# Layer norm, causal attention on token groups and gated expert feed-forward

A Trainium2 kernel in raw Bass for eight cores, and a series of changes to it. Each change is traced through the code, then its result is given.

The kernel takes 4096 rows as 32 tiles of 128 and normalizes each tile. Every tile passes through shared and expert feed-forward units, and tiles 12 to 15 and 28 to 31 also pass through attention. One generator, `steps()`, fixes the order of the work, and each engine's block walks it and emits only its own part. Normalized tiles reach the matmuls through PE transposes copied out by ScalarE, counted in `a_tr`, or for tiles from 16 on through DMA transposes counted in `d_xt`. `GU_NO` and `TR_NO` number the units and transposes in step order, so waits on `p_gu`, `v_h` and `a_tr` can name exact counts. On the tensor engine the dictionary `free` records, per PSUM bank, which count shows that the bank has been emptied.

## The inputs

The reference program's inputs, by name, type and shape, before any split over the cores:

~~~text
L0_attn_x: float32 [4, 8192, 1024]
L0_attn_w_in: float32 [3072, 1024]
L0_attn_b_in: float32 [3072]
L0_attn_w_out: float32 [1024, 1024]
L0_attn_b_out: float32 [1024]
L0_ffn_w1: float32 [8, 1024, 128]
L0_ffn_w2: float32 [8, 1024, 128]
L0_ffn_w3: float32 [8, 128, 1024]
L0_ffn_ws1: float32 [1024, 256]
L0_ffn_ws2: float32 [1024, 256]
L0_ffn_ws3: float32 [256, 1024]
L0_ffn_wr: float32 [1024, 8]
~~~

## The kernel

This version passes the check below. Parts that the changes do not touch are left out, as marked.

~~~python
import contextlib
import numpy as np
import concourse.bass as bass
import concourse.mybir as mybir
from concourse.bass_utils import run_bass_kernel_spmd
F32 = mybir.dt.float32
BF16 = mybir.dt.bfloat16
AF = mybir.ActivationFunctionType
ALU = mybir.AluOpType
AX = mybir.AxisListType.X
f32 = np.float32
P = 128
C = 1024
CI = 8
E = 8
NQ = 4
NB = 10
EPS = f32(1e-5)
NEG = -1.0e9
TINY = 2.0e-38
GROUPS = ((0, 1), (0, 2), (0, 3), (0, 0), (1, 1), (1, 2), (1, 3), (1, 0))
NTILE = 32
ATT0 = (12, 28)
UNITS = ("s0", "s1", 0, 1, 2, 3)
NRES = 3
NPB = 6
NWQK = 2
BATCH = [(n,) for n in range(8)] + [(n, n + 1) for n in range(8, 16, 2)] + [(n,) for n in range(16, NTILE)]
BATCH_OF = {n: k for k, b in enumerate(BATCH) for n in b}
def shared_steps(g):
    for n in range(4 * g, 4 * g + 4):
        yield ("gu", n, "s0")
    yield ("rank", g)
    for n in range(4 * g, 4 * g + 4):
        yield ("gu", n, "s1")
        if n == 4 * g:
            yield ("gate", g)
def attention_steps(seg, fill):
    for hp in range(8):
        yield ("score", seg, hp, 0)
        if hp < 7:
            yield ("q", seg, hp + 1)
        yield ("pnorm", seg, hp, 0)
        yield ("score", seg, hp, 1)
        if hp < 7:
            yield ("k", seg, hp + 1)
        yield ("pnorm", seg, hp, 1)
        yield ("score", seg, hp, 2)
        if 2 <= hp <= 5:
            yield ("v", seg, 1, hp - 2)
        yield ("down", fill + hp, 0)
        yield ("pnorm", seg, hp, 2)
        yield ("score", seg, hp, 3)
        yield ("down", fill + hp, 1)
        if hp >= 1:
            yield ("av", seg, hp - 1)
        yield ("pnorm", seg, hp, 3)
def first_steps():
    early = {3: [(0, "s0"), (1, "s0")], 4: [(2, "s0"), (3, "s0")], 5: [(0, "s1")], 6: [(1, "s1")]}
    for n in range(8):
        yield ("ln_stat", n)
        yield ("ln_sd", n)
        if n > 0:
            yield ("xt", n - 1)
        yield ("ln_norm", n)
        for piece in early.get(n - 1, ()):
            yield ("gu_mm", *piece)
    yield ("xt", 7)
    for n in range(4):
        yield ("gu_out", n, "s0")
    yield ("gu_out", 0, "s1")
    yield ("gu_out", 1, "s1")
    yield ("rank", 0)
    yield ("gu", 2, "s1")
    yield ("gu", 3, "s1")
    yield ("gate", 0)
    for n in range(4, 8):
        yield ("gu", n, "s0")
        if n < 7:
            yield ("ht", n - 4, "s1")
    yield ("rank", 1)
    units = [("gu", n, "s1") for n in range(4, 8)]
    units += [("gu", n, u) for u in (0, 1) for n in range(8)]
    units += [("gu", n, "s0") for n in range(8, 12)] + [("gu", n, "s1") for n in range(8, 12)]
    units += [("gu", n, u) for u in (0, 1) for n in range(8, 12)]
    units += [("gu", n, u) for u in (2, 3) for n in range(12)]
    after = {
        0: [("ht", 3, "s1"), ("gate", 1)],
        9: [("ln_stat", BATCH_OF[8])], 11: [("ln_sd", BATCH_OF[8])], 12: [("ln_norm", BATCH_OF[8]), ("ln_stat", BATCH_OF[10])],
        14: [("xt", 8), ("ln_sd", BATCH_OF[10])], 15: [("xt", 9), ("ln_norm", BATCH_OF[10])],
        18: [("xt", 10)], 19: [("xt", 11)],
        23: [("rank", 2)], 24: [("gate", 2)],
        37: [("ln_stat", BATCH_OF[12])], 39: [("ln_sd", BATCH_OF[12])], 40: [("ln_norm", BATCH_OF[12])],
        43: [("xt", 12)], 44: [("xt", 13), ("ln_stat", BATCH_OF[14])], 46: [("ln_sd", BATCH_OF[14])],
        47: [("ln_norm", BATCH_OF[14])], 50: [("xt", 14)], 51: [("xt", 15)],
    }
    waiting = []
    for m, (_, n, u) in enumerate(units):
        yield ("gu", n, u)
        if waiting and waiting[0][0] <= m - 4:
            yield ("ht", *waiting.pop(0)[1])
        if by_pe(n, u):
            waiting.append((m, (n, u)))
        yield from after.get(m, ())
        if m in (54, 55, 56, 57):
            yield ("v", 0, 0, m - 54)
def steps():
    yield from first_steps()
    for n in range(4):
        if n == 3:
            yield ("q", 0, 0)
            yield ("k", 0, 0)
        if n < 2:
            yield ("ln_stat", BATCH_OF[16 + n])
        yield ("down", n, 0)
        yield ("down", n, 1)
        if n < 2:
            yield ("ln_sd", BATCH_OF[16 + n])
            yield ("ln_norm", BATCH_OF[16 + n])
    yield from attention_steps(0, 4)
    for g in range(3, 7):
        yield from shared_steps(g)
        if g == 3:
            yield ("av", 0, 7)
        for n in range(4 * g, 4 * g + 4):
            for u in range(4):
                yield ("gu", n, u)
                if n < 26 and u < 3:
                    yield (("ln_stat", "ln_sd", "ln_norm")[u], BATCH_OF[n + 6])
            if g in (4, 5):
                yield ("down", n - 4, 0)
                yield ("down", n - 4, 1)
            if n == 19:
                yield ("wqk", 8)
            if n == 21:
                yield ("wqk", 9)
            if n == 23:
                yield ("wv", 2)
            if n == 26:
                for kc in range(NQ):
                    yield ("v", 1, 0, kc)
                yield ("q", 1, 0)
                yield ("k", 1, 0)
    yield from attention_steps(1, 20)
    yield from shared_steps(7)
    yield ("av", 1, 7)
    for n in range(28, 32):
        for u in range(4):
            yield ("gu", n, u)
    for n in range(28, 32):
        yield ("down", n, 0)
        yield ("down", n, 1)
def by_pe(n, u):
    return n < 12 and u in ("s1", 0, 1)
GU_NO = {}
TR_NO = {}
for _st, *_at in steps():
    if _st in ("gu", "gu_mm"):
        GU_NO[tuple(_at)] = len(GU_NO)
    elif _st in ("xt", "ht"):
        TR_NO[(_st, *_at)] = len(TR_NO)
NHS = 4
NHE = 8
H_AT = {}
for _n, _u in GU_NO:
    if _u == "s1":
        H_AT[(_n, _u)] = ("p" if 4 <= _n < 8 else "s", _n % NHS)
    elif _u != "s0":
        H_AT[(_n, _u)] = ("e", sum(k[0] == "e" for k in H_AT.values()) % NHE)
for _n in range(NTILE):
    H_AT[(_n, "s0")] = H_AT[(_n, "s1")]
H_DONE = {}
_sent = {}
for _n, _u in GU_NO:
    if _u == "s0":
        continue
    if by_pe(_n, _u):
        H_DONE[(_n, _u)] = ("pe", TR_NO[("ht", _n, _u)] + 1)
        continue
    if _n >= 12 and _u in (0, 1, 2):
        continue
    _at = H_AT[(_n, 0 if _n >= 12 and _u == 3 else _u)]
    _sent[_at] = _sent.get(_at, 0) + 1
    H_DONE[(_n, _u)] = ("dma", _at, _sent[_at])
    if _n >= 12 and _u == 3:
        for _k in range(3):
            H_DONE[(_n, _k)] = H_DONE[(_n, 3)]
H_BEFORE = {}
_last = {}
for _n, _u in GU_NO:
    if _u == "s1":
        continue
    _k = (_n, "s1") if _u == "s0" else (_n, _u)
    H_BEFORE[(_n, _u)] = _last.get(H_AT[_k])
    _last[H_AT[_k]] = _k
E_BANK = {}
# ... lines 197 to 203 left out
H_SENT = {}
for _a in ATT0:
    for (_n, _u), (_how, *_done) in H_DONE.items():
        if _n < _a and _how == "dma":
            H_SENT[(_a, _done[0])] = max(_done[1], H_SENT.get((_a, _done[0]), 0))
def p_sent(slot, seg):
    return len(range(slot, 32 * (seg + 1), NPB))
GU_LAST = {n: max(GU_NO[(n, u)] for u in UNITS) for n in range(NTILE)}
def build_nc():
    nc = bass.Bass("TRN2", target_bir_lowering=False)
    dx = nc.dram_tensor("x", [4096, C], F32, kind="ExternalInput").ap()
    dout = nc.dram_tensor("out", [4096, C], F32, kind="ExternalOutput").ap()
    dwqk = nc.dram_tensor("wqk", [8, 2, P, 4, 256], F32, kind="ExternalInput").ap()
    dwv = nc.dram_tensor("wv", [2, 4, P, 2, 512], F32, kind="ExternalInput").ap()
    dwo = nc.dram_tensor("wo", [CI, P, C], F32, kind="ExternalInput").ap()
    dbqk = nc.dram_tensor("bqk", [P, 16], F32, kind="ExternalInput").ap()
    dbv = nc.dram_tensor("bv", [P, 8], F32, kind="ExternalInput").ap()
    dbo = nc.dram_tensor("bo", [1, C], F32, kind="ExternalInput").ap()
    dwgu = nc.dram_tensor("wgu", [4, 4, P, 2, 512], F32, kind="ExternalInput").ap()
    dwsh = nc.dram_tensor("wsh", [4, P, 2, 520], F32, kind="ExternalInput").ap()
    dw3 = nc.dram_tensor("w3", [NB, P, C], F32, kind="ExternalInput").ap()
    xv = dx.rearrange("(s q p r) c -> s r q p c", s=2, q=NQ, p=P, r=4)
    ov = dout.rearrange("(s q p r) c -> s r q p c", s=2, q=NQ, p=P, r=4)
    ctx = contextlib.ExitStack()
    with ctx:
        A = ctx.enter_context
        Wgu = A(nc.sbuf_tensor("Wgu", [P, 4, CI, 512], BF16))
        Wsh = A(nc.sbuf_tensor("Wsh", [P, CI, 520], BF16))
        W3 = A(nc.sbuf_tensor("W3", [P, NB, C], BF16))
        Wo = A(nc.sbuf_tensor("Wo", [P, CI, C], BF16))
        Wqk = A(nc.sbuf_tensor("Wqk", [P, NWQK, CI, 256], BF16))
        Wv = A(nc.sbuf_tensor("Wv", [P, CI, 512], BF16))
        bqk = A(nc.sbuf_tensor("bqk_sb", [P, 16], F32))
        bv = A(nc.sbuf_tensor("bv_sb", [P, 8], F32))
        bo = A(nc.sbuf_tensor("bo_sb", [P, C], F32))
        ident = A(nc.sbuf_tensor("ident", [P, P], BF16))
        cmask = A(nc.sbuf_tensor("cmask", [P, P], BF16))
        tie = A(nc.sbuf_tensor("tie", [P, E, E], F32))
        XF = A(nc.sbuf_tensor("XF", [P, 2, C], F32))
        xn_tm = A(nc.sbuf_tensor("xn_tm", [P, 2, C], BF16))
        XN = A(nc.sbuf_tensor("XN", [P, 8, CI, P], BF16))
        bns = A(nc.sbuf_tensor("bns", [P, 2, 2, 6], F32))
        mv = A(nc.sbuf_tensor("mv", [P, 4, 2], F32))
        sd = A(nc.sbuf_tensor("sd", [P, 4], F32))
        rs = A(nc.sbuf_tensor("rs", [P, 4], F32))
        zc = A(nc.sbuf_tensor("zc", [P, NQ, E], F32))
        zm = A(nc.sbuf_tensor("zm", [P, NQ], F32))
        zy = A(nc.sbuf_tensor("zy", [P, NQ, E], F32))
        zt = A(nc.sbuf_tensor("zt", [P, NQ, E], F32))
        zd = A(nc.sbuf_tensor("zd", [P, NQ, E, E], F32))
        rank = A(nc.sbuf_tensor("rank", [P, NQ, E], F32))
        zq = A(nc.sbuf_tensor("zq", [P, NQ, E], F32))
        zw = A(nc.sbuf_tensor("zw", [P, NQ, E], F32))
        zs = A(nc.sbuf_tensor("zs", [P, NQ], F32))
        gate = A(nc.sbuf_tensor("gate", [P, 16, E], F32))
        sil = A(nc.sbuf_tensor("sil", [P, 4, 256], BF16))
        hss = A(nc.sbuf_tensor("hss", [P, NHS, 256], BF16))
        hse = A(nc.sbuf_tensor("hse", [P, NHE, 256], BF16))
        HT = A(nc.sbuf_tensor("HT", [P, 8, NB, P], BF16))
        res = A(nc.sbuf_tensor("res", [P, NRES, C], F32))
        Qs = A(nc.sbuf_tensor("Qs", [P, 2, 512], BF16))
        Ks = A(nc.sbuf_tensor("Ks", [P, 2, 512], BF16))
        Vs = A(nc.sbuf_tensor("Vs", [P, NQ, C], BF16))
        Pb = A(nc.sbuf_tensor("Pb", [P, 3, NQ, 2, P], BF16))
        PT = A(nc.sbuf_tensor("PT", [P, 2, 12, 256], BF16))
        OFM = A(nc.sbuf_tensor("OFM", [P, CI, 512], BF16))
        nmx = A(nc.sbuf_tensor("nmx", [P, 4, 2], F32))
        zz = A(nc.sbuf_tensor("zz", [P, 4, 2], F32))
        rz = A(nc.sbuf_tensor("rz", [P, 4, 2], F32))
        PS = A(nc.psum_tensor("PS", [P, 8, 512], F32))
        XFalt = Wqk[:, :, :, :].rearrange("p s c k -> p (s c k)").bitcast(F32)
        PTflat = PT[:, :, :, :].rearrange("p s b q -> p (s b q)")
        XFalt2 = Wv[:, :, :].rearrange("p c k -> p (c k)").bitcast(F32)
        def xf(n):
            if 4 <= n < 8:
                return XFalt2[:, C * (n - 4):C * (n - 3)] if n < 6 else res[:, n - 6, :]
            k = n % 4 if n < 16 else n % 2
            return XF[:, k, :] if k < 2 else XFalt[:, C * (k - 2):C * (k - 1)]
        def xn_at(n):
            if 4 <= n < 12:
                k = n - 4
                place = (OFM[:, 2 * k:2 * k + 2, :].rearrange("p a t -> p (a t)") if k < 4 else
                         Pb[:, k - 3].rearrange("p c h k -> p (c h k)") if k < 6 else
                         (Qs, Ks)[k - 6][:, :, :].rearrange("p a t -> p (a t)"))
                return place.rearrange("p (c t) -> p c t", c=CI)
            return XN[:, n % 8, :, :]
        def ht_at(n):
            if n < 4:
                return PTflat[:, 1280 * n:1280 * (n + 1)].rearrange("p (b t) -> p b t", b=NB)
            return HT[:, (n - 4) % 8, :, :]
        def h_at(n, u):
            kind, k = H_AT[(n, u)]
            return {"s": hss, "e": hse, "p": Pb[:, 0].rearrange("p c h k -> p c (h k)")}[kind][:, k, :]
        def pb_at(slot):
            if slot < 3:
                return Pb[:, slot]
            h = hss[:, :, :] if slot == 5 else hse[:, 4 * (slot - 3):4 * (slot - 2), :]
            return h.rearrange("p c (h k) -> p c h k", h=2)
        def h_block(u):
            return 8 if u == "s1" else 2 * u
        def ps_bf16(b):
            return PS[:, b, :].bitcast(BF16).rearrange("p (b t) -> p b t", t=P)
        def x_of(n):
            s, r = GROUPS[n // 4]
            return xv[s, r, n % 4]
        def o_of(n):
            s, r = GROUPS[n // 4]
            return ov[s, r, n % 4]
        def sem(name):
            return A(nc.semaphore(name))
        d_x0 = [sem(f"d_x0{i}") for i in range(8)]
        d_x = [sem(f"d_x{i}") for i in range(4)]
        d_xt = [sem(f"d_xt{i}") for i in range(2)]
        d_h = {("s", i): sem(f"d_hs{i}") for i in range(NHS)}
        d_h.update({("e", i): sem(f"d_he{i}") for i in range(NHE)})
# ... lines 319 to 324 left out
        d_w3 = sem("d_w3")
        d_wo = sem("d_wo")
        d_wqk = [sem(f"d_wqk{i}") for i in range(NWQK)]
        d_wv = sem("d_wv")
        g_const = sem("g_const")
        g_bo = sem("g_bo")
        p_gu = sem("p_gu")
        p_dn = sem("p_dn")
        p_q = sem("p_q")
        p_k = sem("p_k")
        p_v = sem("p_v")
        p_sc = sem("p_sc")
        p_av = sem("p_av")
        p_tr = sem("p_tr")
        v_st = sem("v_st")
        v_mv = sem("v_mv")
        v_rs = sem("v_rs")
        v_xn = sem("v_xn")
        v_zc = sem("v_zc")
        v_z = sem("v_z")
        v_zg = sem("v_zg")
        v_h = sem("v_h")
        v_add = sem("v_add")
        v_q = sem("v_q")
        v_mx = sem("v_mx")
        v_rz = sem("v_rz")
        v_pn = sem("v_pn")
        a_sd = sem("a_sd")
        a_sil = sem("a_sil")
        a_t = sem("a_t")
        a_k = sem("a_k")
        a_v = sem("a_v")
        a_exp = sem("a_exp")
        a_av = sem("a_av")
        a_tr = sem("a_tr")
        def wait_x(eng, n):
            if n < 8:
                eng.wait_ge(d_x0[n], 16)
            elif n < 16:
                eng.wait_ge(d_x[n % 4], 16 * (n // 4 - 1))
            else:
                eng.wait_ge(d_x[n % 2], 16 * (2 + (n - 16) // 2 + 1))
        with nc.Block() as block:
            @block.sync
            def _(sy):
                for n in range(8):
                    sy.dma_start(out=xf(n), in_=x_of(n)).then_inc(d_x0[n], 16)
                for st, *at in steps():
                    if st == "ln_norm":
                        for n in BATCH[at[0]]:
                            if n < 16:
                                continue
                            sy.wait_ge(v_xn, n + 1)
                            sy.wait_ge(p_gu, GU_LAST[n - 16 if n < 20 else n - 8] + 1)
                            sy.dma_start_transpose(out=xn_at(n), in_=xn_tm[:, n % 2, :]).then_inc(d_xt[n % 2], 16)
                    elif st == "gu":
                        n, u = at
                        if u == "s0" or by_pe(n, u):
                            continue
                        if n < 12:
# ... lines 385 to 417 left out
            def _(gp):
                gp.dma_start(out=Wsh[:].rearrange("p (a b) k -> p a b k", a=4),
                             in_=dwsh.rearrange("a p b k -> p a b k")).then_inc(d_wsh, 16)
                def load_wgu(u):
                    gp.dma_start(out=Wgu[:, u].rearrange("p (a b) k -> p a b k", a=4),
                                 in_=dwgu[u].rearrange("a p b k -> p a b k")).then_inc(d_wgu[u], 16)
# ... lines 424 to 427 left out
                gp.affine_select(
                    ident[:], ident[:], pattern=[[1, P]], compare_op=ALU.is_equal,
                    fill=0.0, base=0, channel_multiplier=-1).then_inc(g_const, 1)
                gp.wait_ge(g_const, 2)
                gp.affine_select(
                    cmask[:], cmask[:], pattern=[[-1, P]], compare_op=ALU.is_ge,
                    fill=NEG, base=0, channel_multiplier=1).then_inc(g_const, 1)
                gp.wait_ge(g_const, 3)
                gp.affine_select(
                    tie[:], tie[:], pattern=[[1, E], [-1, E]], compare_op=ALU.is_ge,
                    fill=TINY, base=-1, channel_multiplier=0).then_inc(g_const, 1)
                def load_wqk(n):
                    if n >= NWQK:
                        gp.wait_ge(p_k, n - NWQK + 1)
                    gp.dma_start(out=Wqk[:, n % NWQK].rearrange("p (a b) k -> p a b k", a=2),
                                 in_=dwqk[n % 8].rearrange("a p b k -> p a b k")).then_inc(d_wqk[n % NWQK], 16)
                def load_wv(i):
                    if i > 0:
                        gp.wait_ge(p_v, 4 * i)
                    gp.dma_start(out=Wv[:].rearrange("p (a b) k -> p a b k", a=4),
                                 in_=dwv[i % 2].rearrange("a p b k -> p a b k")).then_inc(d_wv, 16)
                def load_x(n):
                    gp.dma_start(out=xf(n), in_=x_of(n)).then_inc(d_x[n % 4 if n < 16 else n % 2], 16)
                def load_res(m):
                    if m >= NRES:
                        gp.wait_ge(d_out[m % NRES], 16 * (m // NRES))
                    gp.dma_start(out=res[:, m % NRES, :], in_=x_of(m)).then_inc(d_res[m % NRES], 16)
# ... lines 455 to 461 left out
                load_wgu(2)
                gp.dma_start(out=bqk[:], in_=dbqk).then_inc(d_bias, 16)
                gp.dma_start(out=bv[:], in_=dbv).then_inc(d_bias, 16)
                gp.dma_start(out=bo[:], in_=dbo.broadcast_to([P, C])).then_inc(d_bias, 16)
                load_wgu(3)
                gp.wait_ge(v_xn, 8)
                for m in range(NRES):
                    load_res(m)
                gp.dma_start(out=W3[:], in_=dw3.rearrange("b p c -> p b c")).then_inc(d_w3, 16)
                load_wv(0)
                for st, *at in steps():
                    if st == "ln_norm":
                        for n in BATCH[at[0]]:
                            k = n + 4 if n < 14 else n + 2
                            if n < 8 or n in (14, 15) or k >= NTILE:
                                continue
                            gp.wait_ge(v_xn, n + 1)
                            load_x(k)
                        if at[0] == BATCH_OF[10]:
                            gp.dma_start(out=Wo[:], in_=dwo.rearrange("k p c -> p k c")).then_inc(d_wo, 16)
                        if at[0] == BATCH_OF[14]:
                            gp.wait_ge(v_xn, 16)
                            load_wqk(0)
                            load_wqk(1)
                    elif st == "wqk":
                        load_wqk(*at)
                    elif st == "wv":
                        load_wv(*at)
                    elif st == "k":
                        seg, hp = at
                        n = 8 * seg + hp
                        if n + NWQK < 16 and n + NWQK not in (8, 9):
                            load_wqk(n + NWQK)
                    elif st == "v":
                        seg, half, kc = at
                        i = 2 * seg + half
                        if kc == 3 and i in (0, 2):
                            load_wv(i + 1)
                    elif st == "down" and at[1] == 1:
                        m = at[0]
                        if m + 1 in range(12, 16) or m + 1 in range(28, 32):
# ... lines 503 to 508 left out
                        if 0 < m < NTILE - 2:
                            load_res(m + 2)
            @block.tensor
            def _(t_):
                free = {}
                def bank_wait(*banks):
                    for b in banks:
                        if b in free:
                            t_.wait_ge(*free[b])
                def wait_attended(seg):
                    if seg == 0:
                        t_.wait_ge(a_tr, TR_NO[("xt", 15)] + 1)
                    else:
                        for a in (30, 31):
                            t_.wait_ge(d_xt[a % 2], 16 * ((a - 16) // 2 + 1))
                for st, *at in steps():
                    if st in ("gu", "gu_mm"):
                        n, u = at
                        i = GU_NO[(n, u)]
                        b = 2 + i % 6
                        if u == "s0":
                            if n < 16:
                                t_.wait_ge(a_tr, TR_NO[("xt", n)] + 1)
                            else:
                                t_.wait_ge(d_xt[n % 2], 16 * ((n - 16) // 2 + 1))
                            t_.wait_ge(d_wsh, 16)
                            w, k0, nk = Wsh, 0, 264
# ... lines 536 to 541 left out
                        xn = xn_at(n)
                        for ci in range(CI):
                            ins = t_.matmul(PS[:, b, 0:nk], xn[:, ci, :], w[:, ci, k0:k0 + nk],
                                            start=(ci == 0), stop=(ci == CI - 1))
                        ins.then_inc(p_gu, 1)
                        free[b] = (v_h, i + 1)
                    elif st == "xt":
                        (n,) = at
                        i = TR_NO[("xt", n)]
                        b = i % 2
                        if n == 0:
                            t_.wait_ge(g_const, 6)
                        t_.wait_ge(v_xn, n + 1)
                        bank_wait(b)
                        for ci in range(CI):
                            ins = t_.transpose(ps_bf16(b)[:, ci, :], xn_tm[:, n % 2, P * ci:P * (ci + 1)], ident[:])
                        ins.then_inc(p_tr, 1)
                        free[b] = (a_tr, i + 1)
                    elif st == "ht":
                        n, u = at
                        i = TR_NO[("ht", n, u)]
                        b = i % 2
                        t_.wait_ge(v_h, GU_NO[(n, u)] + 1)
# ... lines 565 to 567 left out
                        ins.then_inc(p_tr, 1)
                        free[b] = (a_tr, i + 1)
                    elif st == "down":
                        m, h = at
                        ht = ht_at(m)
                        attended = m - 12 if 12 <= m < 16 else m - 28
                        if h == 0:
                            for how, *done in sorted({H_DONE[(m, u)] for u in UNITS[1:]}, key=str):
                                if how == "pe":
                                    t_.wait_ge(a_tr, done[0])
                                else:
                                    t_.wait_ge(d_h[done[0]], 16 * done[1])
                            if m == 0:
                                t_.wait_ge(d_w3, 16)
                            if m in ATT0:
                                t_.wait_ge(d_wo, 16)
                                t_.wait_ge(a_av, 8 if m == 12 else 16)
                        cols = slice(512 * h, 512 * (h + 1))
                        bank_wait(h)
                        for k in range(NB):
                            ins = t_.matmul(PS[:, h, :], ht[:, k, :], W3[:, k, cols], start=(k == 0),
                                            stop=(k == NB - 1 and not 0 <= attended < 4))
                        if 0 <= attended < 4:
                            for k in range(CI):
                                ins = t_.matmul(PS[:, h, :], OFM[:, k, 128 * attended:128 * (attended + 1)],
                                                Wo[:, k, cols], start=False, stop=(k == CI - 1))
                        ins.then_inc(p_dn, 1)
                        free[h] = (v_add, 2 * m + h + 1)
                    elif st in ("q", "k"):
                        seg, hp = at
                        n = 8 * seg + hp
                        k = 0 if st == "q" else 1
                        s0 = ATT0[seg] % 8
                        if st == "q" and hp == 0:
                            wait_attended(seg)
                        t_.wait_ge(d_wqk[n % NWQK], 16 * (n // NWQK + 1))
                        b = E_BANK[(st, n)]
                        bank_wait(b)
                        for ci in range(CI):
                            ins = t_.matmul(PS[:, b, :], Wqk[:, n % NWQK, ci, 128 * k:128 * (k + 1)],
                                            XN[:, s0:s0 + 4, ci, :], start=(ci == 0), stop=(ci == CI - 1))
                        ins.then_inc((p_q, p_k)[k], 1)
                        free[b] = ((v_q, a_k)[k], n + 1)
                    elif st == "v":
                        seg, half, kc = at
                        i = 8 * seg + 4 * half + kc
                        b = E_BANK[("v", i)]
                        t_.wait_ge(d_wv, 16 * (2 * seg + half + 1))
                        if half == 0 and kc == 0:
                            wait_attended(seg)
                        bank_wait(b)
                        for ci in range(CI):
                            ins = t_.matmul(PS[:, b, :], XN[:, ATT0[seg] % 8 + kc, ci, :], Wv[:, ci, :],
                                            start=(ci == 0), stop=(ci == CI - 1))
                        ins.then_inc(p_v, 1)
                        free[b] = (a_v, i + 1)
                    elif st == "score":
                        seg, hp, j = at
                        n = 8 * seg + hp
# ... lines 627 to 633 left out
                        for h in range(2):
                            hd = slice(64 * h, 64 * (h + 1))
                            t_.matmul(PS[:, b + h, 0:w], Qs[hd, n % 2, 128 * j:128 * (j + 1)], Ks[hd, n % 2, 0:w],
                                      start=True, stop=False)
                        for h in range(2):
# ... lines 639 to 642 left out
                    elif st == "av":
# ... lines 644 to 650 left out
                        bank_wait(b)
                        for half in range(2):
                            nc_ = 2 * (half + 1)
                            for c in range(nc_):
                                q0 = 128 if c == nc_ - 1 else 0
                                for h in range(2):
                                    ins = t_.matmul(
                                        PS[64 * h:64 * (h + 1), b, 256 * half + q0:256 * (half + 1)],
                                        Vs[:, c, 128 * hp + 64 * h:128 * hp + 64 * (h + 1)],
                                        PT[:, n % 2, 4 * half + 2 * c + h, q0:256],
                                        start=(c == 0), stop=(c == nc_ - 1))
                        ins.then_inc(p_av, 1)
                        free[b] = (a_av, n + 1)
            @block.vector
            def _(v):
                for st, *at in steps():
# ... lines 667 to 676 left out
                    elif st == "ln_norm":
# ... lines 678 to 682 left out
                        for n in BATCH[k]:
                            c = n % 4
                            if 2 <= n < 18:
                                v.wait_ge(p_tr, TR_NO[("xt", n - 2)] + 1)
                            elif n >= 18:
                                v.wait_ge(d_xt[n % 2], 16 * ((n - 16) // 2))
                            v.tensor_scalar(
                                out=xn_tm[:, n % 2, :], in0=xf(n), scalar1=mv[:, c, 0:1], scalar2=rs[:, c:c + 1],
                                op0=ALU.subtract, op1=ALU.mult).then_inc(v_xn, 1)
                    elif st == "rank":
# ... lines 693 to 695 left out
                        v.wait_ge(v_zc, 4 * g + 4)
                        v.tensor_reduce(zm[:], zc[:], axis=AX, op=ALU.max).then_inc(v_z, 1)
                        v.tensor_tensor(zd[:], zc[:, :, None, :].broadcast_to([P, NQ, E, E]),
                                        zc[:, :, :, None].broadcast_to([P, NQ, E, E]), op=ALU.subtract).then_inc(v_z, 1)
                        v.wait_ge(v_z, 5 * g + 1)
                        v.tensor_tensor(zy[:], zc[:], zm[:, :, None].broadcast_to([P, NQ, E]),
# ... lines 702 to 797 left out
            def _(s):
                for st, *at in steps():
                    if st == "ln_sd":
# ... lines 801 to 803 left out
                        if BATCH[k][0] >= 4:
                            s.wait_ge(v_rs, BATCH_OF[BATCH[k][-1] - 4] + 1)
                        s.activation(out=sd[:, n0:n0 + nn], in_=mv[:, n0:n0 + nn, 1], func=AF.Sqrt, bias=EPS).then_inc(a_sd, 1)
                    elif st in ("gu", "gu_out"):
# ... lines 808 to 810 left out
                        nk = 128 if u in ("s0", "s1") else 256
                        s.wait_ge(p_gu, i + 1)
                        if i >= 4:
                            s.wait_ge(v_h, i - 3)
# ... lines 815 to 821 left out
                    elif st == "xt":
                        (n,) = at
                        i = TR_NO[("xt", n)]
                        s.wait_ge(p_tr, i + 1)
                        s.activation(out=xn_at(n), in_=ps_bf16(i % 2), func=AF.Identity).then_inc(a_tr, 1)
                    elif st == "ht":
                        n, u = at
# ... lines 829 to 831 left out
                        s.activation(out=ht_at(n)[:, k:k + 2, :], in_=ps_bf16(i % 2)[:, 0:2, :],
                                     func=AF.Identity).then_inc(a_tr, 1)
                    elif st == "k":
                        seg, hp = at
# ... lines 836 to 844 left out
                    elif st == "v":
# ... lines 846 to 848 left out
                        if seg == 1 and kc == 0:
                            s.wait_ge(p_av, 4 if half == 0 else 8)
                        s.activation(out=Vs[:, kc, 512 * half:512 * (half + 1)], in_=PS[:, E_BANK[("v", i)], :],
                                     func=AF.Identity).then_inc(a_v, 1)
                    elif st == "score":
# ... lines 854 to 859 left out
                        if i % 32 < NPB and i % NPB >= 3:
                            for k in range(4):
                                place = ("s", k) if i % NPB == 5 else ("e", 4 * (i % NPB - 3) + k)
                                if (ATT0[seg], place) in H_SENT:
                                    s.wait_ge(d_h[place], 16 * H_SENT[(ATT0[seg], place)])
                        for h in range(2):
                            s.activation(out=pb_at(i % NPB)[:, 0:j + 1, h, :],
# ... lines 867 to 887 left out
    def by_runs(a, w):
        return np.ascontiguousarray(w.reshape(a, CI // a, P, -1).transpose(0, 2, 1, 3))
# ... lines 890 to 916 left out
~~~

## The check

Each version is built for the chip and then run in the instruction-level simulator with its race detector on. The run must end, and the outputs must be finite and agree with the reference within bounds. A version can fail by a data race (a PSUM bank conflict among them), a semaphore race, a deadlock, NaN or inf, wrong values, a read of memory that it has not written, or a refusal by the build. The simulator fills memory that was never written with NaN and refuses most reads of bytes that still belong to an earlier tile.

## Change 1, to the kernel above

~~~diff
--- before.py
+++ after.py
@@ -613,8 +613,6 @@
                         i = 8 * seg + 4 * half + kc
                         b = E_BANK[("v", i)]
                         t_.wait_ge(d_wv, 16 * (2 * seg + half + 1))
-                        if half == 0 and kc == 0:
-                            wait_attended(seg)
                         bank_wait(b)
                         for ci in range(CI):
                             ins = t_.matmul(PS[:, b, :], XN[:, ATT0[seg] % 8 + kc, ci, :], Wv[:, ci, :],
~~~

The change removes the call to `wait_attended(seg)` that the tensor engine made before the first "v" matmul of each segment, and keeps the call in the "q" branch. Two things are to be checked: whether segment 0's "v" matmuls read `XN` only after the `a_tr` increments for tiles 12 to 15, and whether segment 1's read it only after the `d_xt` increments for tiles 28 to 31.

`first_steps` yields segment 0's first four "v" steps after entries 54 to 57 of its list `units`, while "q" comes later, in `steps`. The last four transposes are "xt" 12 to 15. They alternate between two banks, so "xt" 14 and 15 wait, through `free[b] = (a_tr, i + 1)`, for tiles 12 and 13. Tiles 14 and 15 are left to the `bank_wait(b)` of a bank from `E_BANK`. Segment 1 decides without that table.

There the four "v" steps follow tile 26's units, and "q" with its `wait_attended(seg)` comes after them. With `kc` 3 the matmul reads `XN` slot 28 % 8 + 3 = 7, which is tile 31, written by `dma_start_transpose`. Tile 31 is the eighth odd tile from 16 on, so it has landed when `d_xt[1]` reaches 128.

Before this read, the vector engine waits only for 16 * ((31 - 16) // 2) = 112. PE's own "s0" waits have by then reached tile 27, with 96. The printed `free` entries name compute counts, and none stands for 128. The matmul reads slot 7 while the DMA may still be writing it, a data race.

Verdict: it fails with a data race.

Result: the version failed with a data race.

~~~text
RaceCondition: Single-core race (core 0)
READ(XN) without proper synchronization with prior op WRITE(XN) that updates d_xt1 to 128, but this READ only waited on d_xt1 >= 112. The prior op is SDMA packets on HWDGE queue of SP (qSPDynamicHW) engines 0,1,2,3,4,5,6,7,8,9,10,11,12,13,14,15 (#108 on engine 0).
Prior Instruction I-315 :  SP DmaTransposeAnt out=[dt.bfloat16@XN_set+7168:[[8192, 128], [128, 8], [1, 128]]] in=[dt.bfloat16@xn_tm_set+1024:[[2048, 128], [1, 1024]]] tile_src_rows=16 tile_src_cols=128  update:S[d_xt1]+=16
Current Instruction I-3851 :  PE Matmult out=[dt.float32@PS_set+1536:[[4096, 128], [1, 512]]] in=[dt.bfloat16@Wv_set:[[4096, 128], [1, 512]], dt.bfloat16@XN_set+7168:[[8192, 128], [1, 128]]] start_tensor_calc=True stop_tensor_calc=False tile_size=(128, 128) tile_position=(0, 0) 
~~~

## Change 2, to the kernel above

~~~diff
--- before.py
+++ after.py
@@ -36,6 +36,10 @@
         if n == 4 * g:
             yield ("gate", g)
 def attention_steps(seg, fill):
+    yield ("q", seg, 0)
+    yield ("k", seg, 0)
+    for kc in range(NQ):
+        yield ("v", seg, 0, kc)
     for hp in range(8):
         yield ("score", seg, hp, 0)
         if hp < 7:
@@ -55,6 +59,8 @@
         if hp >= 1:
             yield ("av", seg, hp - 1)
         yield ("pnorm", seg, hp, 3)
+        if seg == 0 and hp % 2 == 1:
+            yield ("wo", hp // 2)
 def first_steps():
     early = {3: [(0, "s0"), (1, "s0")], 4: [(2, "s0"), (3, "s0")], 5: [(0, "s1")], 6: [(1, "s1")]}
     for n in range(8):
@@ -102,14 +108,9 @@
         if by_pe(n, u):
             waiting.append((m, (n, u)))
         yield from after.get(m, ())
-        if m in (54, 55, 56, 57):
-            yield ("v", 0, 0, m - 54)
 def steps():
     yield from first_steps()
     for n in range(4):
-        if n == 3:
-            yield ("q", 0, 0)
-            yield ("k", 0, 0)
         if n < 2:
             yield ("ln_stat", BATCH_OF[16 + n])
         yield ("down", n, 0)
@@ -123,6 +124,8 @@
         if g == 3:
             yield ("av", 0, 7)
         for n in range(4 * g, 4 * g + 4):
+            if g == 3:
+                yield ("wo", 4 + n % 4)
             for u in range(4):
                 yield ("gu", n, u)
                 if n < 26 and u < 3:
@@ -130,17 +133,8 @@
             if g in (4, 5):
                 yield ("down", n - 4, 0)
                 yield ("down", n - 4, 1)
-            if n == 19:
-                yield ("wqk", 8)
             if n == 21:
-                yield ("wqk", 9)
-            if n == 23:
                 yield ("wv", 2)
-            if n == 26:
-                for kc in range(NQ):
-                    yield ("v", 1, 0, kc)
-                yield ("q", 1, 0)
-                yield ("k", 1, 0)
     yield from attention_steps(1, 20)
     yield from shared_steps(7)
     yield ("av", 1, 7)
@@ -281,11 +275,7 @@
             return XF[:, k, :] if k < 2 else XFalt[:, C * (k - 2):C * (k - 1)]
         def xn_at(n):
             if 4 <= n < 12:
-                k = n - 4
-                place = (OFM[:, 2 * k:2 * k + 2, :].rearrange("p a t -> p (a t)") if k < 4 else
-                         Pb[:, k - 3].rearrange("p c h k -> p (c h k)") if k < 6 else
-                         (Qs, Ks)[k - 6][:, :, :].rearrange("p a t -> p (a t)"))
-                return place.rearrange("p (c t) -> p c t", c=CI)
+                return Wo[:, n - 4, :].rearrange("p (c t) -> p c t", c=CI)
             return XN[:, n % 8, :, :]
         def ht_at(n):
             if n < 4:
@@ -468,7 +458,6 @@
                 for m in range(NRES):
                     load_res(m)
                 gp.dma_start(out=W3[:], in_=dw3.rearrange("b p c -> p b c")).then_inc(d_w3, 16)
-                load_wv(0)
                 for st, *at in steps():
                     if st == "ln_norm":
                         for n in BATCH[at[0]]:
@@ -477,20 +466,22 @@
                                 continue
                             gp.wait_ge(v_xn, n + 1)
                             load_x(k)
-                        if at[0] == BATCH_OF[10]:
-                            gp.dma_start(out=Wo[:], in_=dwo.rearrange("k p c -> p k c")).then_inc(d_wo, 16)
                         if at[0] == BATCH_OF[14]:
                             gp.wait_ge(v_xn, 16)
                             load_wqk(0)
+                            load_wv(0)
                             load_wqk(1)
-                    elif st == "wqk":
-                        load_wqk(*at)
+                    elif st == "wo":
+                        (k,) = at
+                        if k == 0:
+                            gp.wait_ge(p_gu, max(GU_LAST[n] for n in range(4, 12)) + 1)
+                        gp.dma_start(out=Wo[:, k, :], in_=dwo[k], max_dma_last_dim=2048).then_inc(d_wo, 16)
                     elif st == "wv":
                         load_wv(*at)
                     elif st == "k":
                         seg, hp = at
                         n = 8 * seg + hp
-                        if n + NWQK < 16 and n + NWQK not in (8, 9):
+                        if n + NWQK < 16:
                             load_wqk(n + NWQK)
                     elif st == "v":
                         seg, half, kc = at
@@ -515,12 +506,6 @@
                     for b in banks:
                         if b in free:
                             t_.wait_ge(*free[b])
-                def wait_attended(seg):
-                    if seg == 0:
-                        t_.wait_ge(a_tr, TR_NO[("xt", 15)] + 1)
-                    else:
-                        for a in (30, 31):
-                            t_.wait_ge(d_xt[a % 2], 16 * ((a - 16) // 2 + 1))
                 for st, *at in steps():
                     if st in ("gu", "gu_mm"):
                         n, u = at
@@ -580,7 +565,7 @@
                             if m == 0:
                                 t_.wait_ge(d_w3, 16)
                             if m in ATT0:
-                                t_.wait_ge(d_wo, 16)
+                                t_.wait_ge(d_wo, 8 * 16)
                                 t_.wait_ge(a_av, 8 if m == 12 else 16)
                         cols = slice(512 * h, 512 * (h + 1))
                         bank_wait(h)
@@ -599,7 +584,11 @@
                         k = 0 if st == "q" else 1
                         s0 = ATT0[seg] % 8
                         if st == "q" and hp == 0:
-                            wait_attended(seg)
+                            if seg == 0:
+                                t_.wait_ge(a_tr, TR_NO[("xt", 15)] + 1)
+                            else:
+                                for a in (30, 31):
+                                    t_.wait_ge(d_xt[a % 2], 16 * ((a - 16) // 2 + 1))
                         t_.wait_ge(d_wqk[n % NWQK], 16 * (n // NWQK + 1))
                         b = E_BANK[(st, n)]
                         bank_wait(b)
@@ -613,8 +602,6 @@
                         i = 8 * seg + 4 * half + kc
                         b = E_BANK[("v", i)]
                         t_.wait_ge(d_wv, 16 * (2 * seg + half + 1))
-                        if half == 0 and kc == 0:
-                            wait_attended(seg)
                         bank_wait(b)
                         for ci in range(CI):
                             ins = t_.matmul(PS[:, b, :], XN[:, ATT0[seg] % 8 + kc, ci, :], Wv[:, ci, :],
~~~

The change moves each segment's first projections into `attention_steps`, keeps normalized tiles 4 to 11 in `Wo`, loads `Wo` in eight pieces, and reschedules the `Wqk` and `Wv` loads. Two things are to be checked: whether every matmul reading tiles 4 to 11 finishes before a `Wo` load overwrites them, and whether the "q" wait covers the "v" matmuls' reads of `XN`.

`xn_at` puts tiles 4 to 11 in `Wo[:, n - 4, :]`, and only "gu" and "gu_mm" matmuls read those tiles. `first_steps` multiplies 12 tiles × 6 units = 72 units, the last being unit 3 of tile 11, number 71. Piece 0 waits for `p_gu` 72. The Trainium skill's TensorE page says matmuls complete in program order, so every read is over. Pieces 1 to 7 are issued behind that wait. All eight are yielded before "down" 12, which waits for `8 * 16` = 128, all that `d_wo` ever receives.

`attention_steps` yields "q" for pair 0, then "k", then four "v", all on PE's one stream. In segment 0 the "q" wait is for `a_tr` at "xt" 15's number plus one. ScalarE counts these in step order, so tiles 12 to 15 are covered. In segment 1, tiles 30 and 31 give 128 on each `d_xt`, the full sum of eight transposes, so 28 and 29 are covered too.

The moved loads keep their guards: `load_wqk(8)` waits for `p_k` 7, and `load_wv(2)` for `p_v` 8.

Verdict: it passes the check.

Result: the version passed the check.

## Change 3, to the kernel above

~~~diff
--- before.py
+++ after.py
@@ -27,9 +27,10 @@
 NWQK = 2
 BATCH = [(n,) for n in range(8)] + [(n, n + 1) for n in range(8, 16, 2)] + [(n,) for n in range(16, NTILE)]
 BATCH_OF = {n: k for k, b in enumerate(BATCH) for n in b}
-def shared_steps(g):
+ON_ACT = (1, 3)
+def shared_steps(g, begun=0):
     for n in range(4 * g, 4 * g + 4):
-        yield ("gu", n, "s0")
+        yield ("gu_out" if n < 4 * g + begun else "gu", n, "s0")
     yield ("rank", g)
     for n in range(4 * g, 4 * g + 4):
         yield ("gu", n, "s1")
@@ -38,38 +39,40 @@
 def attention_steps(seg, fill):
     for hp in range(8):
         yield ("score", seg, hp, 0)
-        if hp < 7:
-            yield ("q", seg, hp + 1)
+        yield ("q", seg, hp + 1) if hp < 7 else ("down", fill + hp, 0)
+        yield ("score", seg, hp, 1)
         yield ("pnorm", seg, hp, 0)
-        yield ("score", seg, hp, 1)
-        if hp < 7:
-            yield ("k", seg, hp + 1)
+        yield ("k", seg, hp + 1) if hp < 7 else ("gu_mm", ATT0[seg], "s0")
+        yield ("score", seg, hp, 2)
         yield ("pnorm", seg, hp, 1)
-        yield ("score", seg, hp, 2)
         if 2 <= hp <= 5:
             yield ("v", seg, 1, hp - 2)
-        yield ("down", fill + hp, 0)
+        yield ("down", fill + hp, 0 if hp < 7 else 1)
+        yield ("score", seg, hp, 3)
         yield ("pnorm", seg, hp, 2)
-        yield ("score", seg, hp, 3)
-        yield ("down", fill + hp, 1)
-        if hp >= 1:
+        if hp < 7:
+            yield ("down", fill + hp, 1)
+        if 1 <= hp < 7:
             yield ("av", seg, hp - 1)
         yield ("pnorm", seg, hp, 3)
 def first_steps():
     early = {3: [(0, "s0"), (1, "s0")], 4: [(2, "s0"), (3, "s0")], 5: [(0, "s1")], 6: [(1, "s1")]}
-    for n in range(8):
-        yield ("ln_stat", n)
-        yield ("ln_sd", n)
+    for n in range(9):
+        if n < 8:
+            yield ("ln_stat", n)
+            yield ("ln_sd", n)
+        if 1 < n < 8:
+            yield ("xt", n - 2)
         if n > 0:
-            yield ("xt", n - 1)
-        yield ("ln_norm", n)
-        for piece in early.get(n - 1, ()):
+            yield ("ln_norm", n - 1)
+        for piece in early.get(n - 2, ()):
             yield ("gu_mm", *piece)
-    yield ("xt", 7)
     for n in range(4):
         yield ("gu_out", n, "s0")
+    yield ("xt", 6)
     yield ("gu_out", 0, "s1")
     yield ("gu_out", 1, "s1")
+    yield ("xt", 7)
     yield ("rank", 0)
     yield ("gu", 2, "s1")
     yield ("gu", 3, "s1")
~~~

The change reorders `attention_steps` and `first_steps`, adds a "gu_mm" step at the last head pair, narrows the "av" condition, and gives `shared_steps` a `begun` parameter. Two things are to be checked: whether each tile and unit is multiplied exactly once, so that `GU_NO` matches the count in `p_gu`, and whether every head pair gets its "av" step, so that `a_av` reaches the awaited values.

At pair 7 of segment 0, `attention_steps` yields `("gu_mm", ATT0[seg], "s0")`, which is tile 12. `shared_steps(3)`, called with `begun` 0, yields ("gu", 12, "s0") again. The earlier units hold numbers 0 to 71. The first assignment gives this key 72; the second runs with 73 keys and overwrites it with 73.

PE therefore reads `i` = 73 at both steps. The "gu_mm" fills bank 2 + 73 % 6 = 3, raises `p_gu` only to 73 and records `free[b] = (v_h, i + 1)`, which is 74. The repeated step takes bank 3 again and waits for `v_h` 74, which stands at 72. The vector engine's next product needs ScalarE's `sil` result. ScalarE stands at `s.wait_ge(p_gu, i + 1)`, needing 74. The matmul that would supply it is behind PE's wait, so the circle is closed.

`if 1 <= hp < 7:` yields "av" for pairs 0 to 5 and `steps` adds pair 7. Pair 6 is missing, so `a_av` gets at most 7 increments from segment 0 against the 8 that "down" 12 awaits. That second fault lies behind the stuck step, so the circle is met first.

Verdict: it deadlocks.

Result: the version deadlocked.

~~~text
DeadlockException: Deadlock detected!
simulate(): machine quiescent with 5 timeline(s) still parked — deadlock:
  Core 0: ACT waits for PE, PE waits for DVE, DVE waits for ACT.
  Core 0: ACT is stuck at I-7609 (EventSemaphore, just before kernel.py:818): p_gu (Sem151) is 73 and must be >= 74. PE I-2627 (Matmult, kernel.py:547) would add 1, but comes 8 instructions after I-2619, where PE is stuck; 120 more instructions would add to it.
  Core 0: PE is stuck at I-2619 (EventSemaphore, just before kernel.py:547): v_h (Sem166) is 72 and must be >= 74. DVE I-5896 (TensorTensor, kernel.py:753) would add 1, but comes 4 instructions after I-5892, where DVE is stuck; 119 more instructions would add to it.
[cut]
~~~
